# A change to a kernel

A Trainium2 kernel in raw Bass. Each change is traced through the code before it is run; then its result is given, and at the end why.

## The inputs

The reference program's inputs, by name, type and shape:

~~~text
x: float32 [8, 256, 512]
ctx_512: float32 [8, 256, 128]
L0_attn_W_qkv: float32 [512, 4096]
L0_attn_W_z: float32 [512, 2048]
L0_attn_W_b: float32 [512, 16]
L0_attn_W_a: float32 [512, 16]
L0_attn_conv_w: float32 [4096, 4]
L0_attn_dt_bias: float32 [16]
L0_attn_A_log: float32 [16]
L0_attn_norm_weight: float32 [128]
L0_attn_W_out: float32 [2048, 512]
L0_xattn_Wc: float32 [512, 512]
L0_xattn_bc: float32 [512]
L0_ffn_w_gate: float32 [2048, 512]
L0_ffn_w_up: float32 [2048, 512]
L0_ffn_w_down: float32 [512, 2048]
~~~

## The kernel

This version passes the check below. Parts that the changes do not touch are left out, as marked.

~~~python
from contextlib import ExitStack
import concourse.bass as bass
from concourse import mybir
F32 = mybir.dt.float32
F32R = mybir.dt.float32r
F16 = mybir.dt.float16
BF16 = mybir.dt.bfloat16
F8 = mybir.dt.float8e4
I32 = mybir.dt.int32
ALU = mybir.AluOpType
ACT = mybir.ActivationFunctionType
AX_X = mybir.AxisListType.X
P = 128
# ... lines 14 to 16 left out
HK, HV, DK = 8, 16, 128
PAIRS = B // 2
STEPS = HK * PAIRS
W_COLS = 6 * P
TAPS = 4
LEVELS = 6
H = P // 2
HALVES = (slice(0, H), slice(H, P))
# ... lines 25 to 27 left out
def bcast(ap, dim, n):
    u = ap.unsqueeze(dim)
    shape = list(u.shape)
    shape[dim] = n
    return u.to_broadcast(shape)
# ... lines 33 to 39 left out
def prepare(nc, ctx, ident, neg_half, x, W_b, W_a, conv_w, dt_bias, A_log, norm_weight):
    sh = Shared()
    def keep(name, shape, dt):
        return ctx.enter_context(nc.sbuf_tensor(name, shape, dt))
    sh.ident, sh.neg_half = ident, neg_half
    sh.ident16 = keep("ident16", [P, P], F16)
    sh.ones = keep("ones", [P, P], F32)
    sh.mask_ge = keep("mask_ge", [P, P], F32)
    sh.mask_gt = keep("mask_gt", [P, P], F32)
    sh.mask_lt = keep("mask_lt", [P, P], F32)
    sh.ones_r = keep("ones_r", [P, P], F32R)
    sh.mask_lt_r = keep("mask_lt_r", [P, P], F32R)
    sh.join_mask = keep("join_mask", [P, LEVELS, H], F16)
    sh.xn_hi = keep("xn_hi", [P, KT, B * T], F32R)
    sh.xn_lo = keep("xn_lo", [P, KT, B * T], F32R)
    sh.conv_half = keep("conv_half", [P, 4 * HK, TAPS], F32)
    sh.norm_half = keep("norm_half", [P, 1], F32)
    sh.gates = keep("gates", [P, 2 * (STEPS + 1), 16], F32)
    with ExitStack() as st:
        def sb(name, shape, dt):
            return st.enter_context(nc.sbuf_tensor(name, shape, dt))
        def ps(name, shape, dt):
            return st.enter_context(nc.psum_tensor(name, shape, dt))
        def sem(name):
            return st.enter_context(nc.semaphore(name))
# ... lines 65 to 102 left out
        R = TT // 2
        BEFORE = 2
        with nc.Block() as block:
# ... lines 106 to 123 left out
            def _(pool):
# ... lines 125 to 169 left out
                pool.wait_ge(const, 5 + 2 * (LEVELS + 1))
                pool.tensor_copy(sh.ident16[:, :], blocks[:, 0, :]).then_inc(const, 1)
                made = 6 + 2 * (LEVELS + 1)
                for rows in HALVES:
                    pool.wait_ge(const, made)
                    pool.tensor_tensor(sh.join_mask[rows, :, :], blocks[rows, 0:LEVELS, rows], blocks[rows, 1:LEVELS + 1, rows],
                                       ALU.subtract).then_inc(const, 1)
                    pool.wait_ge(const, made + 1)
                    pool.tensor_tensor(sh.join_mask[rows, :, :], sh.join_mask[rows, :, :],
                                       bcast(sh.ident16[rows, rows], 1, LEVELS), ALU.add).then_inc(const, 1)
                    made += 2
            @block.vector
            def _(dve):
# ... lines 183 to 227 left out
                dve.tensor_tensor(y[:, :, :], ps_ba[:, :, HV:], bcast(bias_row[:, :], 1, TT), ALU.add).then_inc(gate_dve, 1)
# ... lines 229 to 250 left out
                dve.tensor_tensor(g[:, :, :], y[:, :, :], bcast(e_alog[:, :], 1, TT), ALU.mult).then_inc(gate_dve, 1)
# ... lines 252 to 267 left out
            def _(pe):
# ... lines 269 to 283 left out
                pe.sem_inc(ba_ps, BEFORE)
# ... lines 285 to 304 left out
            def _(act):
                def copy_turned(i, odd):
                    for k in range(2):
# ... lines 308 to 310 left out
                        act.activation(xn_t[:, odd, k, :], ps_t[k][:, :], ACT.Copy).then_inc(xt_done, 1)
                def copy_gates(i, odd):
                    act.wait_ge(ba_ps, i + 1 + BEFORE)
                    act.activation(ba_t[:, bass.ds(2 * i, 2), :], ps_bat[odd][:, :, :], ACT.Copy).then_inc(ba_done, 1)
                act.sem_inc(ba_done, BEFORE)
# ... lines 316 to 324 left out
                act.activation(beta[:, :, :], ps_ba[:, :, 0:HV], ACT.Tanh, scale=0.5).then_inc(gate_act, 1)
# ... lines 326 to 328 left out
                act.activation(ya[:, :, :], ya[:, :, :], ACT.Exp, scale=-1.0).then_inc(gate_act, 1)
# ... lines 330 to 337 left out
def delta_rule(nc, sh, W_qkv, W_z, out_t):
    with ExitStack() as st:
        def sb(name, shape, dt):
            return st.enter_context(nc.sbuf_tensor(name, shape, dt))
        def ps(name, shape):
            return st.enter_context(nc.psum_tensor(name, shape, F32))
        def sem(name):
            return st.enter_context(nc.semaphore(name))
        N2 = 2 * T
        S = range(2)
# ... lines 348 to 350 left out
        FIRST = 1
# ... lines 352 to 357 left out
        qkv = sb("qkv", [P, 4, N2], F32)
        th = sb("th", [P, 2, N2], F32)
# ... lines 360 to 374 left out
        qk_off = [sb(f"qk_off{s}", [P, P], F32) for s in S]
        a_t = [sb(f"a_t{s}", [P, 4, P], F32) for s in S]
        ia_t = [sb(f"ia_t{s}", [P, 4, P], F32) for s in S]
# ... lines 378 to 383 stand in the diff
        i_less_r = [sb(f"i_less_r{s}", [P, 4, H], F16) for s in S]
        squared = [sb(f"squared{s}", [P, 4, P], F32) for s in S]
        inv_r = [sb(f"inv_r{s}", [P, 4, P], F32R) for s in S]
# ... lines 387 to 394 left out
        o_ss = [sb(f"o_ss{s}", [P, 4], F32) for s in S]
# ... lines 396 to 398 left out
        bank_a = [ps(f"bank_a{s}", [P, 4, P]) for s in S]
        bank_b = [ps(f"bank_b{s}", [P, 4, P]) for s in S]
        bank_c = [ps(f"bank_c{s}", [P, 4, P]) for s in S]
        w_in = [sem(f"w_in{i}") for i in range(RAW)]
        w_hi_done, w_lo_done = sem("w_hi_done"), sem("w_lo_done")
        proj_ps = sem("proj_ps")
        proj_ev = sem("proj_ev")
        conv = sem("conv")
# ... lines 407 to 413 stand in the diff
            return bank[:, 2 * which:2 * which + 2, :].rearrange("p a (h c) -> p (a h) c", h=2)
        kk_ps, qk_ps, d_ps, mask_done = two("kk_ps"), two("qk_ps"), two("d_ps"), two("mask_done")
        kk_done, qk_done, kk_off_done, qk_off_done = two("kk_done"), two("qk_done"), two("kk_off_done"), two("qk_off_done")
        decay_done, a_done, half_done, ia_done = two("decay_done"), two("a_done"), two("half_done"), two("ia_done")
        low_done, quarter_go, attn_done = two("low_done"), sem("quarter_go"), two("attn_done")
        v_ps, v_done, x0_done, t0_ps = two("v_ps"), two("v_done"), two("x0_done"), two("t0_ps")
        r_ps, r_done, x_ps, x_done, t_done = two("r_ps"), two("r_done"), two("x_ps"), two("x_done"), two("t_done")
# ... lines 421 to 423 left out
        o_ps, o0_done, o1_done, oss_done, ovar = two("o_ps"), two("o0_done"), two("o1_done"), two("oss_done"), two("ovar")
        opow, on_done, ot_ps, out_done, out_dma = two("opow"), two("on_done"), two("ot_ps"), two("out_done"), two("out_dma")
        with nc.Block() as zero:
            @zero.sync
            def _(sp):
# ... lines 429 to 431 left out
                for s in S:
                    sp.sem_inc(out_dma[s], 16 * FIRST)
            @zero.tensor
            def _(pe):
                pe.sem_inc(ss_ps, FIRST)
            @zero.scalar
            def _(act):
                for s in S:
                    act.sem_inc(o0_done[s], FIRST)
                act.sem_inc(proj_ev, BANKS)
                act.sem_inc(z_th_done, FIRST)
            @zero.gpsimd
            def _(pool):
# ... lines 445 to 448 left out
                for s in S:
                    pool.memset(o[s][:, :, :], 0.0)
                    pool.memset(inv_r[s][:, :, :].bitcast(F32), 0.0)
                pool.sem_inc(len_done, FIRST)
            @zero.vector
            def _(dve):
                dve.memset(conv_in[:, :, :, :], 0.0)
                for z in (z_raw, z_th):
# ... lines 457 to 462 stand in the diff
                    dve.sem_inc(done, FIRST)
        with nc.Block() as block:
            @block.sync
            def _(sp):
# ... lines 467 to 492 left out
                for s in S:
                    sp.wait_ge(out_dma[s], 16 * (STEPS + 2 + FIRST))
            @block.tensor
            def _(pe):
                def blocks(s):
                    return slice(T * s, T * s + P), slice(T * s + P, T * s + T), slice(T * s, T * s + T)
                def project(n, g, p, first, last):
                    tok = bass.ds(N2 * p, N2)
                    for part in range(first, last):
# ... lines 502 to 508 left out
                        pe.matmul(out, w_hi[:, k, cols], sh.xn_lo[:, k, tok], start=False, stop=False)
                        product = pe.matmul(out, w_hi[:, k, cols], sh.xn_hi[:, k, tok], start=False, stop=(k == KT - 1))
                        if k == KT - 1:
# ... lines 512 to 518 stand in the diff
                        pe.matmul(bank_b[s][:, :, :], sh.mask_lt_r[:, :], g_mask[s][:, 0, :, :], start=False,
                                  stop=True).then_inc(d_ps[s], 1)
                def key_scores(n, made):
# ... lines 522 to 527 stand in the diff
                        pe.matmul(bank_a[s][:, 2, :], k[:, b1], k[:, b1], start=True, stop=True).then_inc(kk_ps[s], 1)
                def query_scores(n):
                    for s in S:
                        b0, b1, both = blocks(s)
                        pe.wait_ge(res_done[s], 2 * n + FIRST)
                        pe.matmul(bank_b[s][:, 0:2, :], qkv[:, 1, b0], qkv[:, 0, both], start=True, stop=True)
                        pe.matmul(bank_b[s][:, 2, :], qkv[:, 1, b1], qkv[:, 0, b1], start=True,
                                  stop=True).then_inc(qk_ps[s], 1)
                def values(n):
                    pe.wait_ge(silu_done, 3 * n + 1)
                    for s in S:
                        pe.wait_ge(qk_off_done[s], n + 1)
                        for hb in range(4):
                            k, e = hb // 2, hb % 2
# ... lines 542 to 557 stand in the diff
                        if l == 0:
                            pe.wait_ge(o1_done[s], n + FIRST)
                        if l == LEVELS - 1:
                            pe.wait_ge(low_done[s], n + 1)
                        pe.sem_inc(quarter_go, 1)
                        for hb in range(4):
                            if l == LEVELS - 1:
                                last = pe.matmul(folded(bank_c[s])[H:, hb, :], a_low[s][0:H, hb, :], inv[s][0:H, hb, :],
                                                 start=True, stop=True)
                            else:
                                for rows in HALVES:
                                    last = pe.matmul(folded(bank_c[s])[rows, hb, :], a_half[s][rows, hb, :],
                                                     inv[s][rows, hb, :], start=True, stop=True)
                        last.then_inc(r_ps[s], 1)
# ... lines 572 to 583 stand in the diff
                                for rows in HALVES:
                                    pe.matmul(folded(bank_a[s])[rows, hb, :], inv_t[s][rows, hb, :],
                                              i_less_r[s][rows, hb, :], start=True, stop=True)
                            for hb in range(4):
                                for rows in HALVES:
                                    last = pe.matmul(folded(bank_a[s], 1)[rows, hb, :], i_less_r[s][rows, hb, :],
                                                     inv_t[s][rows, hb, :], start=True, stop=True)
                        last.then_inc(x_ps[s], 1)
                def solve(n, k, s):
                    if k == 0:
                        pe.wait_ge(v_done[s], n + 1)
                        pe.wait_ge(x_done[s], 2 * n + 2)
                    else:
                        pe.wait_ge(o0_done[s], n + 1 + FIRST)
                        pe.wait_ge(vr_done[s], n + 1)
                    for e in range(2):
                        last = pe.matmul(bank_c[s][:, e, :], inv_r[s][:, 2 * k + e, :], v_r[s][:, e, :],
                                         start=True, stop=True)
                    last.then_inc(w_ps[s], 1)
                def residual(n, k, s, projects):
                    pe.wait_ge(w0_done[s], 2 * n + k + 1)
                    if k == 0:
                        pe.wait_ge(ia_done[s], n + 1)
                        pe.wait_ge(*((decay_done[s], n + 2) if projects else (out_done[s], n + 1)))
# ... lines 608 to 613 left out
                def correct(n, k, s):
                    pe.wait_ge(res_done[s], 2 * n + k + 1 + FIRST)
# ... lines 616 to 624 left out
                def outputs(n, k, s):
                    pe.wait_ge(w_done[s], 2 * n + k + 1)
                    for e in range(2):
                        last = pe.matmul(bank_c[s][:, e, :], attn_t[s][:, 2 * k + e, :], w[s][:, 2 * k + e, :],
                                         start=True, stop=True)
# ... lines 630 to 635 stand in the diff
                    last.then_inc(ss_ps, 1)
                def to_channels(n, behind_values):
                    for s in S:
# ... lines 639 to 645 left out
                def step(n, g, p):
                    projects = p is not None
                    def parts(first, last):
# ... lines 649 to 655 stand in the diff
                    parts(5, 7)
                    level_r(n, 1)
                    values(n)
                    level_x(n, 1)
                    parts(7, 8)
                    level_r(n, 2)
                    parts(8, 9)
# ... lines 663 to 667 left out
                    parts(11, 12)
                    level_r(n, 4)
                    parts(12, 14)
                    level_x(n, 4)
                    parts(14, 16)
                    level_r(n, 5)
# ... lines 674 to 711 stand in the diff
                step(STEPS, None, None)
                to_channels(STEPS + 1, False)
            @block.scalar
            def _(act):
                def tile_copy(n, j):
                    act.wait_ge(proj_ps, TILES * n + j + 1)
                    src = proj[j % BANKS][:, :]
                    if j < 4:
                        by_batch = src.rearrange("p (b t) -> p b t", b=2)
                        act.wait_ge(conv, CONVS * n + FIRST)
                        act.activation(conv_in[:, j, :, TAPS - 1:], by_batch, ACT.Copy)
                        act.wait_ge(*((qk_ps[1], n + 1) if j < 2 else (v_ps[1], n + 1)))
                        act.activation(qkv[:, j, :].rearrange("p (b t) -> p b t", b=2), by_batch, ACT.Copy,
                                       scale=taps[:, j, TAPS - 1:]).then_inc(proj_ev, 1)
                    else:
                        act.wait_ge(z_done, n + 1 + FIRST)
                        act.activation(z_raw[:, j - 4, :], src, ACT.Copy).then_inc(proj_ev, 1)
# ... lines 729 to 742 stand in the diff
                        if used is not None:
                            act.wait_ge(attn_done[s], used)
                        act.activation(decay[s][:, :, :], bank_b[s][:, :, :], ACT.Exp).then_inc(decay_done[s], 1)
                def key_off(n, used):
                    for s in S:
                        act.wait_ge(kk_done[s], n + 1)
# ... lines 749 to 759 stand in the diff
                        act.wait_ge(v_ps[s], n + 1)
                        act.activation(v_r[s][:, :, :], bank_b[s][:, 0:2, :], ACT.Copy, scale=k_len[:, 2 * s:2 * s + 1])
                        act.activation(v[s][:, 0:2, :], bank_b[s][:, 0:2, :], ACT.Copy, scale=k_len[:, 2 * s:2 * s + 1])
                        act.activation(v[s][:, 2:4, :], bank_b[s][:, 2:4, :], ACT.Copy,
                                       scale=k_len[:, 2 * s + 1:2 * s + 2]).then_inc(v_done[s], 1)
                def step(n, project, next_g):
                    act.wait_ge(conv, CONVS * n + FIRST)
                    act.wait_ge(ss_ps, n + FIRST)
                    act.activation(th[:, :, :], qkv[:, 2:4, :], ACT.Tanh).then_inc(th_done, 1)
# ... lines 769 to 812 stand in the diff
                            act.activation(w[s][:, 2 * k:2 * k + 2, :], bank_c[s][:, 0:2, :],
                                           ACT.Copy).then_inc(w0_done[s], 1)
                    w_copy(0)
                    if project:
                        tile_copy(n, 3)
                        if next_g is not None:
                            split(next_g, 3)
                        tile_copy(n, 4)
                    for s in S:
                        act.wait_ge(o_ps[s], 2 * n + 1)
                        act.activation(o[s][:, 0:2, :], bank_c[s][:, 0:2, :], ACT.Copy).then_inc(o0_done[s], 1)
                    for s in S:
                        act.wait_ge(v2_done[s], n + 1)
                        act.activation(v_r[s][:, :, :], v[s][:, 2:4, :], ACT.Copy).then_inc(vr_done[s], 1)
                    for s in S:
                        for e in range(2):
                            last = act.activation(o_off[s][:, e, :], bank_b[s][:, 2 + e, :], ACT.Copy,
                                                  scale=gate_off[:, s, e:e + 1])
                        last.then_inc(off_done[s], 1)
                    w_copy(1)
                    if project:
                        key_off(n + 1, n + 1)
# ... lines 835 to 855 stand in the diff
                    at = 2 * k + j if j < 2 else CONVS // 4 * j + k
                    out = qkv[:, j, :].rearrange("p (b t) -> p b t", b=2)
                    if k == 0:
                        dve.wait_ge(proj_ev, TILES * n + j + 1 + BANKS)
                    else:
                        dve.wait_ge(conv, CONVS * n + (at - 1 if j < 2 else at) + FIRST)
                    dve.scalar_tensor_tensor(out=out, in0=conv_in[:, j, :, k:k + T], scalar=taps[:, j, k:k + 1], in1=out,
                                             op0=ALU.mult, op1=ALU.add).then_inc(conv, 1)
                def silu(n, i):
                    tiles, places = (slice(2, 4), slice(0, 2)) if i == 0 else (slice(i - 1, i), slice(i - 1, i))
                    dve.wait_ge(th_done, 2 * n + (1 if i == 0 else 2))
                    dve.scalar_tensor_tensor(out=qkv[:, tiles, :], in0=th[:, places, :], scalar=1.0, in1=qkv[:, tiles, :],
                                             op0=ALU.add, op1=ALU.mult).then_inc(silu_done, 1)
# ... lines 869 to 873 left out
                def variances(n):
                    for s in S:
                        dve.wait_ge(oss_done[s], n + 1)
# ... lines 877 to 880 left out
                def gated(n):
                    dve.wait_ge(z_done, n + FIRST)
                    for s in S:
                        dve.wait_ge(ot_ps[s], n + 1)
                        dve.wait_ge(out_dma[s], 16 * (n + FIRST))
# ... lines 886 to 888 left out
                def z_gate(n):
                    dve.wait_ge(z_th_done, n + FIRST)
# ... lines 891 to 894 left out
                def key_gate(n):
                    dve.wait_ge(ss_ps, n + FIRST)
                    dve.tensor_scalar(sumsq[:, :], bank_a[0][:, 3, 0:8], EPS, None, ALU.add).then_inc(ss_done, 1)
                    dve.wait_ge(ss_done, n)
                    dve.reciprocal(k_inv[:, :], sumsq[:, 4:8]).then_inc(inv_done, 1)
                    dve.wait_ge(inv_done, n)
                    dve.tensor_tensor(gate[:, :, :].rearrange("p s (k e) -> p s k e", k=2),
                                      sh.gates[:, bass.ds(2 * n, 2), 0:4].rearrange("p s (k e) -> p s k e", k=2),
                                      bcast(k_inv[:, :].rearrange("p (s k) -> p s k", k=2), 3, 2),
                                      ALU.mult).then_inc(gate_done, 1)
                def off_gate(n):
# ... lines 906 to 908 left out
                    dve.tensor_tensor(gate_off[:, :, 2:4], sh.gates[:, bass.ds(2 * n, 2), 6:8],
                                      bcast(k_inv[:, :].rearrange("p (s k) -> p s k", k=2)[:, :, 0], 2, 2),
                                      ALU.mult).then_inc(gate_done, 1)
                    for s in S:
                        dve.wait_ge(ovar[s], n)
                    dve.tensor_copy(q_eps_last[:, :], q_eps[:, :]).then_inc(eps_done, 1)
                    dve.wait_ge(eps_done, 2 * n - 1)
                    dve.tensor_scalar(q_eps[:, :], sumsq[:, 0:4], float(DK) * EPS, None, ALU.mult).then_inc(eps_done, 1)
                def key_diagonal(n, s):
                    dve.wait_ge(kk_ps[s], n + 1)
                    dve.tensor_tensor(kk_diag[s][:, :, :], bank_a[s][:, 0:3:2, :], bcast(sh.mask_gt[:, :], 1, 2),
                                      ALU.mult).then_inc(kk_done[s], 1)
                def matrix(n, s, used):
                    dve.wait_ge(kk_done[s], n + 1)
                    dve.wait_ge(decay_done[s], n + 1)
                    if used is not None:
                        dve.wait_ge(gate_done, 2 * used - 1)
                        dve.wait_ge(ia_done[s], used)
                        dve.wait_ge(low_done[s], used)
                    for hb in range(4):
                        last = dve.scalar_tensor_tensor(out=a_t[s][:, hb, :], in0=decay[s][:, hb, :],
# ... lines 930 to 935 stand in the diff
                                                 bcast(sh.ident[rows, rows], 1, 4), ALU.add)
                    last.then_inc(half_done[s], 1)
                    dve.wait_ge(half_done[s], n + 1)
# ... lines 939 to 944 stand in the diff
                                          ALU.mult).then_inc(qk_done[s], 1)
                    silu(n, 0)
                    def attention(s):
                        dve.wait_ge(qk_done[s], n + 1)
                        for hb in range(4):
                            last = dve.scalar_tensor_tensor(out=attn_t[s][:, hb, :], in0=decay[s][:, hb, :],
                                                            scalar=gate[:, s, hb:hb + 1], in1=qk_diag[s][:, hb // 2, :],
                                                            op0=ALU.mult, op1=ALU.mult)
                        last.then_inc(attn_done[s], 1)
                    def taps_of(*which):
                        if project:
                            for j, k in which:
                                tap(n, j, k)
                    for l in range(LEVELS):
                        for s in S:
                            dve.wait_ge(r_ps[s], LEVELS * n + l + 1)
# ... lines 961 to 963 left out
                            else:
                                dve.tensor_tensor(i_less_r[s][:, :, :], folded(bank_c[s]),
                                                  bcast(sh.join_mask[:, l + 1, :], 1, 4), ALU.mult).then_inc(r_done[s], 1)
# ... lines 967 to 972 left out
                        if l == 2:
                            taps_of((1, 0), (0, 1))
                        if l == 3:
                            taps_of((1, 1), (0, 2), (1, 2))
                        if l == 4:
                            gated(n)
                            if project:
                                silu(n, 1)
# ... lines 981 to 987 stand in the diff
                        for s in S:
                            dve.wait_ge(aw_ps[s], 2 * n + k + 1)
                            dve.tensor_tensor(resid[s][:, 0:2, :], v[s][:, 2 * k:2 * k + 2, :], bank_b[s][:, 0:2, :],
                                              ALU.subtract).then_inc(res_done[s], 1)
                    def add_correction(k, s):
# ... lines 993 to 1003 stand in the diff
                        add_correction(0, s)
                        dve.wait_ge(w_done[s], 2 * n + 1)
                        for e in range(2):
                            last = dve.tensor_scalar(w_decayed[s][:, e, :], w[s][:, e, :], gate_off[:, s, 2 + e:3 + e], None,
# ... lines 1008 to 1016 stand in the diff
                            last = dve.scalar_tensor_tensor(out=v[s][:, 2 + e, :], in0=bank_b[s][:, e, :],
# ... lines 1018 to 1040 stand in the diff
                for j in range(TILES):
                    split(j, j + 1)
# ... lines 1043 to 1048 stand in the diff
                    dve.tensor_copy(taps[:, 0:2, :], by_kind[:, :, bass.ds(g, 1), :].rearrange("p a h j -> p a (h j)"))
                    dve.tensor_copy(taps[:, 2:4, :], sh.conv_half[:, bass.ds(2 * HK + 2 * g, 2), :])
                    dve.drain()
# ... lines 1052 to 1055 left out
                for s in S:
                    dve.wait_ge(ovar[s], STEPS + 1)
                dve.wait_ge(eps_done, 2 * STEPS)
                dve.tensor_copy(q_eps_last[:, :], q_eps[:, :]).then_inc(eps_done, 1)
                dve.wait_ge(eps_done, 2 * STEPS + 1)
# ... lines 1061 to 1063 left out
            def _(pool):
                def normalise(n):
                    for s in S:
                        pool.wait_ge(ovar[s], n + 1)
                        pool.tensor_tensor(o_scale[s][:, :], o_var[s][:, :], sh.neg_half[:, 0:4], ALU.pow).then_inc(opow[s], 1)
                    for s in S:
# ... lines 1070 to 1081 stand in the diff
                        if used is not None:
                            pool.wait_ge(aw_ps[s], used)
                        pool.tensor_tensor(ia_t[s][:, :, :], a_t[s][:, :, :], bcast(sh.ident[:, :], 1, 4),
                                           ALU.add).then_inc(ia_done[s], 1)
# ... lines 1086 to 1100 stand in the diff
                        step(PAIRS * g + p, True)
                step(STEPS, False)
                normalise(STEPS + 1)
        clear_semaphores(nc, w_in[0], out_dma[1])
def attend(nc, ident, neg_half, x, ctx_in, out_t, W_out, Wc, bc, w_gate, w_up, w_down, x2_dram, xq_dram, wq_dram):
    HEADS, GROUPS, HD = 16, 4, 32
# ... lines 1107 to 1117 left out
    with ExitStack() as st:
        def sb(name, shape, dt):
            return st.enter_context(nc.sbuf_tensor(name, shape, dt))
        def sem(name):
            return st.enter_context(nc.semaphore(name))
        def two(name):
            return [sem(f"{name}{u}") for u in U]
# ... lines 1125 to 1178 left out
        wo_in = [sem(f"wo_in{i}") for i in range(4)]
        wo_hi_done, wo_lo_done = sem("wo_hi_done"), sem("wo_lo_done")
        wc_in, wc_ps, wc_t_done, wc_hi_done, wc_done = (sem("wc_in"), sem("wc_ps"), sem("wc_t_done"), sem("wc_hi_done"),
                                                        sem("wc_done"))
        k_zero, ctx_k_in, ctx_v_in, rep_done, k_ps, k_done = (sem("k_zero"), sem("ctx_k_in"), sem("ctx_v_in"),
                                                              sem("rep_done"), sem("k_ps"), sem("k_done"))
        o_in, o_hi_done, o_lo_done, o_used = two("o_in"), two("o_hi_done"), two("o_lo_done"), sem("o_used")
# ... lines 1186 to 1197 left out
        wq_in, wq_dma = [sem(f"wq_in{i}") for i in range(RAW)], two("wq_dma")
        wq_blocks, wq_scaled, wq_steps, wq_round, wq_done = (sem("wq_blocks"), sem("wq_scaled"), sem("wq_steps"),
                                                             sem("wq_round"), sem("wq_done"))
# ... lines 1201 to 1205 left out
        with nc.Block() as block:
            @block.sync
            def _(sp):
# ... lines 1209 to 1226 left out
                def load_chunk(b, i):
# ... lines 1228 to 1230 left out
                    if i < 4:
                        rows = (w_gate, w_up)[i // 2].rearrange("(n p) d -> n p d", p=P)
# ... lines 1233 to 1326 left out
            def _(pe):
                PIECES = 4 * KE // 2
                def project(b, first, last):
# ... lines 1330 to 1351 left out
                def keys(b, half):
# ... lines 1353 to 1357 left out
                    for i in range(2):
                        for k in range(2):
                            rows = k_rep[:, k, 2 * half + i, :, :].rearrange("p j d -> p (j d)")
# ... lines 1361 to 1459 left out
            def _(act):
# ... lines 1461 to 1476 left out
                def keys(b, half):
# ... lines 1478 to 1480 left out
                    for j in range(PER):
                        rows = slice(HD * j, HD * j + HD)
# ... lines 1483 to 1766 left out
            def _(pool):
                pool.memset(k_blocks[:, :, :, :], 0.0).then_inc(k_zero, 1)
                def scale(b, u):
# ... lines 1770 to 1849 left out
def feed_forward(nc, ident_f32, x2_dram, xq_dram, wq_dram, out):
    I = 4 * D
# ... lines 1852 to 1859 left out
    with ExitStack() as st:
        def sb(name, shape, dt):
            return st.enter_context(nc.sbuf_tensor(name, shape, dt))
        def sem(name):
            return st.enter_context(nc.semaphore(name))
# ... lines 1865 to 1892 left out
        g_ps, silu_done, in_done = sem("g_ps"), sem("gsilu_done"), sem("in_done")
        i_blocks, i8_done, iq_done = sem("i_blocks"), [two(f"i8_done{u}") for u in U], sem("iq_done")
        iq_ps, iqt_done = two("iq_ps"), two("iqt_done")
        d_ps, y_done = sem("dn_ps"), sem("y_done")
# ... lines 1897 to 2167 left out
~~~

## The check

Each version is built for the chip and then run in the instruction-level simulator with its race detector on. The run must end, and the outputs must be finite and agree with the reference within bounds. A version can fail by a data race, a semaphore race, a deadlock, NaN or inf, wrong values, a read of memory that it has not written, or a refusal by the build. The simulator fills memory that was never written with NaN and refuses most reads of bytes that still belong to an earlier tile. The race detector takes semaphore waits and drains, with what follows from them, as order. Queue order serves between TensorE's matmuls and transposes, except in the row-tile case below; on another engine it does not order a compute instruction's write after an earlier compute instruction's read, whatever the distance. It also counts as data races, when nothing orders them, two engines on one PSUM bank and 32-partition quadrant, reads included; two matmuls from different row tiles of one tiling mode into one bank and quadrant; and two Pool instructions in which different Q7 cores both read or both write the same 16 partitions, the cores being counted from each operand's start partition. A wait on an engine's compute instruction covers its earlier compute instructions. Most reads of SBUF or PSUM bytes last written under another tensor's name are refused, padding included.

## Change 1, to the kernel above

~~~diff
--- before.py
+++ after.py
@@ -378,6 +378,7 @@
         attn_t = [sb(f"attn_t{s}", [P, 4, P], F32) for s in S]
         a_half = [sb(f"a_half{s}", [P, 4, H], F16) for s in S]
         a_low = [sb(f"a_low{s}", [P, 4, H], F16) for s in S]
+        g_cols = sb("g_cols", [P, 2, 8], F32)
         g_mask = [sb(f"g_mask{s}", [P, 2, 4, P], F32R) for s in S]
         inverse = [sb(f"inverse{s}", [P, 2, 4, H], F16) for s in S]
         inv, inv_t = ([inverse[s][:, which, :, :] for s in S] for which in range(2))
@@ -407,7 +408,7 @@
         th_done, silu_done = sem("th_done"), sem("silu_done")
         sq_done, ss_ps, ss_done, len_done = sem("sq_done"), sem("ss_ps"), sem("ss_done"), sem("len_done")
         z_th_done, z_done = sem("z_th_done"), sem("z_done")
-        inv_done, gate_done, eps_done = sem("inv_done"), sem("gate_done"), sem("eps_done")
+        inv_done, gate_done, eps_done, cols_done = sem("inv_done"), sem("gate_done"), sem("eps_done"), sem("cols_done")
         def two(name):
             return [sem(f"{name}{s}") for s in S]
         def folded(bank, which=0):
@@ -457,6 +458,7 @@
                     dve.memset(z[:, :, :], 0.0)
                 dve.memset(gate[:, :, :], 0.0)
                 dve.memset(gate_off[:, :, :], 0.0)
+                dve.memset(g_cols[:, :, :], 0.0)
                 dve.memset(q_eps[:, :], 1.0)
                 dve.memset(q_eps_last[:, :], 1.0)
                 for done in (conv, z_done, *o1_done, *res_done):
@@ -512,7 +514,7 @@
                             product.then_inc(proj_ps, 1)
                 def decay_sums(n, free):
                     for s in S:
-                        pe.wait_ge(mask_done[s], 2 * n + 2)
+                        pe.wait_ge(mask_done[s], n + 1)
                         if free is not None:
                             pe.wait_ge(out_done[s], free)
                         pe.matmul(bank_b[s][:, :, :], sh.mask_lt_r[:, :], g_mask[s][:, 1, :, :], start=True, stop=False)
@@ -522,6 +524,8 @@
                     if made is not None:
                         pe.wait_ge(silu_done, made)
                     for s in S:
+                        if made is not None:
+                            pe.wait_ge(x_done[s], 2 * n)
                         b0, b1, both = blocks(s)
                         k = qkv[:, 1, :]
                         pe.matmul(bank_a[s][:, 0:2, :], k[:, b0], k[:, both], start=True, stop=True)
@@ -542,16 +546,15 @@
                             at = T * s + P * k
                             last = pe.transpose(bank_b[s][:, hb, :], qkv[:, 2 + e, at:at + P], sh.ident[:, :])
                         last.then_inc(v_ps[s], 1)
-                def first_inverse(n):
-                    for s in S:
-                        pe.wait_ge(x0_done[s], n + 1)
-                        pe.wait_ge(kk_off_done[s], n + 1)
-                        pe.sem_inc(quarter_go, 1)
-                        for hb in range(4):
-                            for rows in HALVES:
-                                last = pe.transpose(bank_a[s][rows, 0, :].bitcast(F16)[:, H * hb:H * hb + H],
-                                                    inv_t[s][rows, hb, :], sh.ident16[rows, rows])
-                        last.then_inc(t0_ps[s], 1)
+                def first_inverse(n, s):
+                    pe.wait_ge(x0_done[s], n + 1)
+                    pe.wait_ge(kk_off_done[s], n + 1)
+                    pe.sem_inc(quarter_go, 1)
+                    for hb in range(4):
+                        for rows in HALVES:
+                            last = pe.transpose(bank_a[s][rows, 0, :].bitcast(F16)[:, H * hb:H * hb + H],
+                                                inv_t[s][rows, hb, :], sh.ident16[rows, rows])
+                    last.then_inc(t0_ps[s], 1)
                 def level_r(n, l):
                     for s in S:
                         pe.wait_ge(t_done[s], LEVELS * n + l + 1)
@@ -572,12 +575,20 @@
                 def level_x(n, l):
                     for s in S:
                         pe.wait_ge(r_done[s], LEVELS * n + l + 1)
-                        if l == LEVELS - 1:
-                            pe.wait_ge(x_done[s], 2 * n + 1)
                         pe.sem_inc(quarter_go, 1)
                         if l == LEVELS - 1:
                             for hb in range(4):
-                                last = pe.matmul(folded(bank_a[s], 1)[0:H, hb, :], i_less_r[s][H:, hb, :], inv_t[s][H:, hb, :],
+                                last = pe.matmul(folded(bank_c[s])[0:H, hb, :], i_less_r[s][H:, hb, :], inv[s][H:, hb, :],
+                                                 start=True, stop=True)
+                        elif l == LEVELS - 2:
+                            up, low = HALVES
+                            for hb in range(4):
+                                pe.matmul(folded(bank_a[s])[up, hb, :], inv_t[s][up, hb, :], i_less_r[s][up, hb, :],
+                                          start=True, stop=True)
+                                pe.matmul(folded(bank_a[s])[low, hb, :], i_less_r[s][low, hb, :], inv_t[s][low, hb, :],
+                                          start=True, stop=True)
+                            for hb in range(4):
+                                last = pe.matmul(folded(bank_a[s], 1)[up, hb, :], i_less_r[s][up, hb, :], inv_t[s][up, hb, :],
                                                  start=True, stop=True)
                         else:
                             for hb in range(4):
@@ -630,6 +641,7 @@
                     last.then_inc(o_ps[s], 1)
                 def sums_of_squares(n):
                     pe.wait_ge(sq_done, n + 1)
+                    pe.wait_ge(x_done[0], 2 * n + 1)
                     for c in range(8):
                         last = pe.matmul(bank_a[0][:, 3, c:c + 1], th[:, c // 4, P * (c % 4):P * (c % 4) + P], sh.ones[:, 0:1],
                                          start=True, stop=True)
@@ -649,7 +661,11 @@
                         if projects:
                             project(n, g, p, first, last)
                     query_scores(n)
-                    parts(0, 4)
+                    parts(0, 2)
+                    first_inverse(n, 0)
+                    parts(2, 3)
+                    first_inverse(n, 1)
+                    parts(3, 4)
                     level_r(n, 0)
                     parts(4, 5)
                     level_x(n, 0)
@@ -674,38 +690,36 @@
                     if projects:
                         decay_sums(n + 1, n + 1)
                     level_x(n, 5)
-                    parts(16, 18)
-                    for s in S:
-                        solve(n, 0, s)
+                    parts(16, 17)
                     if projects:
                         sums_of_squares(n)
-                        key_scores(n + 1, 3 * n + 3)
+                    for s in S:
+                        solve(n, 0, s)
+                    parts(17, 18)
                     for s in S:
                         residual(n, 0, s, projects)
                     parts(18, 19)
                     for s in S:
                         correct(n, 0, s)
-                    parts(19, 20)
+                    if projects:
+                        key_scores(n + 1, 3 * n + 3)
                     for s in S:
                         outputs(n, 0, s)
                         between(n, s)
+                    parts(19, 20)
+                    for s in S:
+                        solve(n, 1, s)
                     parts(20, 21)
                     for s in S:
-                        solve(n, 1, s)
-                    parts(21, 22)
-                    for s in S:
                         residual(n, 1, s, projects)
-                    parts(22, 23)
+                    parts(21, 23)
                     for s in S:
                         correct(n, 1, s)
                     parts(23, 24)
                     for s in S:
                         outputs(n, 1, s)
-                    if projects:
-                        first_inverse(n + 1)
                 decay_sums(0, None)
                 key_scores(0, None)
-                first_inverse(0)
                 with pe.Fori(0, HK) as g:
                     with pe.Fori(0, PAIRS) as p:
                         step(PAIRS * g + p, g, p)
@@ -729,14 +743,22 @@
                 def split(g, j):
                     act.wait_ge(w_in[j % RAW], 16 * (TILES // RAW * g + j // RAW + 1))
                     act.activation(w_hi[:, :, P * j:P * j + P], w_raw[j % RAW][:, :, :], ACT.Copy).then_inc(w_hi_done, 1)
-                def squares(n):
-                    for s in S:
-                        act.wait_ge(o0_done[s], n + FIRST)
-                        act.wait_ge(o1_done[s], n + FIRST)
+                def squares(n, s):
+                    act.wait_ge(o0_done[s], n + FIRST)
+                    act.wait_ge(o1_done[s], n + FIRST)
+                    for hb in range(4):
+                        last = act.activation(squared[s][:, hb, :], o[s][:, hb, :], ACT.Square,
+                                              accum_out=o_ss[s][:, hb:hb + 1])
+                    last.then_inc(oss_done[s], 1)
+                def mask_gates(n, s, copied):
+                    if copied is not None:
+                        act.wait_ge(cols_done, copied)
+                        act.wait_ge(d_ps[s], copied)
+                    for i in range(2):
                         for hb in range(4):
-                            last = act.activation(squared[s][:, hb, :], o[s][:, hb, :], ACT.Square,
-                                                  accum_out=o_ss[s][:, hb:hb + 1])
-                        last.then_inc(oss_done[s], 1)
+                            last = act.activation(g_mask[s][:, i, hb, :], sh.mask_ge[:, :], ACT.Copy,
+                                                  scale=g_cols[:, s, 4 * i + hb:4 * i + hb + 1])
+                    last.then_inc(mask_done[s], 1)
                 def decays(n, used):
                     for s in S:
                         act.wait_ge(d_ps[s], n + 1)
@@ -749,11 +771,10 @@
                         if used is not None:
                             act.wait_ge(yz_ps[s], used)
                         act.activation(kk_off[s][:, :], bank_a[s][:, 1, :], ACT.Copy).then_inc(kk_off_done[s], 1)
-                def inverse_turned(n):
-                    for s in S:
-                        act.wait_ge(t0_ps[s], n + 1)
-                        act.activation(inv[s].rearrange("p h c -> p (h c)"),
-                                       bank_a[s][:, 0, :].bitcast(F16), ACT.Copy).then_inc(t_done[s], 1)
+                def inverse_turned(n, s):
+                    act.wait_ge(t0_ps[s], n + 1)
+                    act.activation(inv[s].rearrange("p h c -> p (h c)"),
+                                   bank_a[s][:, 0, :].bitcast(F16), ACT.Copy).then_inc(t_done[s], 1)
                 def value_copies(n):
                     act.wait_ge(len_done, n + FIRST)
                     for s in S:
@@ -769,44 +790,51 @@
                     for s in S:
                         act.wait_ge(qk_done[s], n + 1)
                         act.activation(qk_off[s][:, :], bank_b[s][:, 1, :], ACT.Copy).then_inc(qk_off_done[s], 1)
-                    squares(n)
+                    for s in S:
+                        inverse_turned(n, s)
+                        squares(n, s)
                     if project:
                         tile_copy(n, 0)
                     for l in range(LEVELS):
+                        if project and l == LEVELS - 1:
+                            decays(n + 1, n + 1)
                         for s in S:
                             act.wait_ge(x_ps[s], LEVELS * n + l + 1)
-                            x = folded(bank_a[s], 1)
                             if l < LEVELS - 2:
                                 act.activation(inverse[s][:, :, :, :].rearrange("p w h c -> p (w h c)"),
                                                bank_a[s][:, :, :].rearrange("p a c -> p (a c)"),
                                                ACT.Copy).then_inc(t_done[s], 1)
                             elif l == LEVELS - 2:
                                 act.activation(inv[s], folded(bank_a[s]), ACT.Copy).then_inc(t_done[s], 1)
-                                act.activation(inv_t[s][H:, :, :], x[H:, :, :], ACT.Copy)
-                                for rows in HALVES:
-                                    last = act.activation(inv_r[s][rows, :, rows], x[rows, :, :], ACT.Copy)
-                                last.then_inc(x_done[s], 1)
                             else:
-                                act.activation(inv_r[s][0:H, :, H:], x[0:H, :, :], ACT.Copy).then_inc(x_done[s], 1)
+                                act.activation(inv_r[s][0:H, :, H:], folded(bank_c[s])[0:H, :, :],
+                                               ACT.Copy).then_inc(x_done[s], 1)
                         if l == 0:
                             for s in S:
                                 act.wait_ge(a_done[s], n + 1)
                                 act.activation(a_low[s][0:H, :, :], a_t[s][0:H, :, H:], ACT.Copy).then_inc(low_done[s], 1)
                         if l == 1:
                             value_copies(n)
+                        if l == LEVELS - 2:
+                            for s in S:
+                                act.activation(inv_r[s][0:H, :, 0:H], folded(bank_a[s], 1)[0:H, :, :], ACT.Copy)
+                                act.activation(inv_r[s][H:, :, H:], folded(bank_a[s])[H:, :, :],
+                                               ACT.Copy).then_inc(x_done[s], 1)
                         if project:
                             if l in (1, 3):
                                 tile_copy(n, 1 + l // 2)
+                            if l == 2:
+                                for s in S:
+                                    mask_gates(n + 1, s, n + 1)
                             if l == 3:
                                 act.wait_ge(conv, CONVS * n + CONVS // 2 + FIRST)
                                 act.wait_ge(silu_done, 3 * n + 1)
                                 act.activation(th[:, :, :], qkv[:, 0:2, :], ACT.Tanh).then_inc(th_done, 1)
+                            if l == LEVELS - 2:
+                                act.wait_ge(silu_done, 3 * n + 3)
+                                act.activation(th[:, :, :], qkv[:, 0:2, :], ACT.Square).then_inc(sq_done, 1)
                             if next_g is not None and l in (0, 1, 5):
                                 split(next_g, l if l < 2 else 2)
-                    if project:
-                        decays(n + 1, n + 1)
-                        act.wait_ge(silu_done, 3 * n + 3)
-                        act.activation(th[:, :, :], qkv[:, 0:2, :], ACT.Square).then_inc(sq_done, 1)
                     def w_copy(k):
                         for s in S:
                             act.wait_ge(w_ps[s], 4 * n + 2 * k + 1)
@@ -835,21 +863,22 @@
                         tile_copy(n, 5)
                         act.wait_ge(proj_ev, TILES * n + TILES + BANKS)
                         act.activation(z_th[:, :, :], z_raw[:, :, :], ACT.Tanh, scale=0.5).then_inc(z_th_done, 1)
-                        inverse_turned(n + 1)
                     if next_g is not None:
                         for j in (4, 5):
                             split(next_g, j)
                 for j in range(TILES):
                     split(0, j)
+                for s in S:
+                    mask_gates(0, s, None)
                 decays(0, None)
                 key_off(0, None)
-                inverse_turned(0)
                 with act.Fori(0, HK) as g:
                     with act.Fori(0, PAIRS - 1) as p:
                         step(PAIRS * g + p, True, None)
                     step(PAIRS * g + PAIRS - 1, True, g + 1)
                 step(STEPS, False, None)
-                squares(STEPS + 1)
+                for s in S:
+                    squares(STEPS + 1, s)
             @block.vector
             def _(dve):
                 def tap(n, j, k):
@@ -930,6 +959,7 @@
                                                         scalar=gate[:, s, hb:hb + 1], in1=kk_diag[s][:, hb // 2, :],
                                                         op0=ALU.mult, op1=ALU.mult)
                     last.then_inc(a_done[s], 1)
+                def first_factors(n, s):
                     dve.wait_ge(a_done[s], n + 1)
                     for rows in HALVES:
                         last = dve.tensor_tensor(a_half[s][rows, :, :], a_t[s][rows, :, rows],
@@ -939,6 +969,9 @@
                     dve.tensor_tensor(inv_t[s], a_half[s][:, :, :], bcast(sh.join_mask[:, 0, :], 1, 4),
                                       ALU.mult).then_inc(x0_done[s], 1)
                 def step(n, project, next_g):
+                    if project:
+                        dve.wait_ge(mask_done[1], n + 1)
+                        dve.tensor_copy(g_cols[:, :, :], sh.gates[:, bass.ds(2 * n + 2, 2), 8:16]).then_inc(cols_done, 1)
                     for s in S:
                         dve.wait_ge(qk_ps[s], n + 1)
                         dve.tensor_tensor(qk_diag[s][:, :, :], bank_b[s][:, 0:3:2, :], bcast(sh.mask_ge[:, :], 1, 2),
@@ -981,7 +1014,7 @@
                                 silu(n, 2)
                         if l == 5:
                             z_gate(n)
-                            taps_of((2, 0))
+                            taps_of((2, 0), (2, 1))
                         if next_g is not None and l in (2, 3):
                             split(l - 2, TILES * next_g + l - 1)
                     def take_residual(k):
@@ -993,11 +1026,8 @@
                         dve.wait_ge(w_ps[s], 4 * n + 2 * k + 2)
                         wk = w[s][:, 2 * k:2 * k + 2, :]
                         dve.tensor_tensor(wk, wk, bank_c[s][:, 0:2, :], ALU.add).then_inc(w_done[s], 1)
-                    if project:
-                        for s in S:
-                            key_diagonal(n + 1, s)
                     take_residual(0)
-                    taps_of((2, 1))
+                    taps_of((2, 2))
                     if next_g is not None:
                         split(2, TILES * next_g + 3)
                     for s in S:
@@ -1008,9 +1038,9 @@
                                                      ALU.mult)
                         last.then_inc(wd_done[s], 1)
                     if project:
+                        for s in S:
+                            key_diagonal(n + 1, s)
                         key_gate(n + 1)
-                        taps_of((2, 2))
-                        matrix(n + 1, 0, n + 1)
                     for s in S:
                         dve.wait_ge(yz_ps[s], n + 1)
                         for e in range(2):
@@ -1018,23 +1048,28 @@
                                                             scalar=gate_off[:, s, e:e + 1], in1=v[s][:, 2 + e, :],
                                                             op0=ALU.mult, op1=ALU.add)
                         last.then_inc(v2_done[s], 1)
+                    if project:
+                        matrix(n + 1, 0, n + 1)
                     taps_of((3, 0))
                     if next_g is not None:
                         split(3, TILES * next_g + 4)
+                    take_residual(1)
+                    if project:
+                        first_factors(n + 1, 0)
+                    for s in S:
+                        add_correction(1, s)
+                    taps_of((3, 1))
                     if project:
                         matrix(n + 1, 1, n + 1)
-                    take_residual(1)
-                    taps_of((3, 1))
-                    for s in S:
-                        add_correction(1, s)
-                    taps_of((3, 2))
-                    if project:
                         off_gate(n + 1)
                     for s in S:
                         dve.wait_ge(o_ps[s], 2 * n + 2)
                         dve.wait_ge(off_done[s], n + 1)
                         dve.tensor_tensor(o[s][:, 2:4, :], bank_c[s][:, 0:2, :], o_off[s][:, :, :],
                                           ALU.subtract).then_inc(o1_done[s], 1)
+                    if project:
+                        first_factors(n + 1, 1)
+                    taps_of((3, 2))
                     if next_g is not None:
                         for j in (4, 5):
                             split(j, TILES * next_g + j + 1)
@@ -1043,6 +1078,7 @@
                 for s in S:
                     key_diagonal(0, s)
                     matrix(0, s, None)
+                    first_factors(0, s)
                 with dve.Fori(0, HK) as g:
                     dve.wait_ge(conv, CONVS * PAIRS * g + FIRST)
                     by_kind = sh.conv_half[:, 0:2 * HK, :].rearrange("p (a h) j -> p a h j", a=2)
@@ -1070,12 +1106,6 @@
                         pool.wait_ge(opow[s], n + 1)
                         pool.tensor_tensor(o[s][:, :, :], o[s][:, :, :], bcast(o_scale[s][:, :], 2, P),
                                            ALU.mult).then_inc(on_done[s], 1)
-                def mask_gates(n):
-                    for s in S:
-                        for i in range(2):
-                            g_cols = sh.gates[:, bass.ds(2 * n + s, 1), 8 + 4 * i:12 + 4 * i].rearrange("p a h -> p (a h)")
-                            pool.tensor_tensor(g_mask[s][:, i, :, :], bcast(sh.mask_ge[:, :], 1, 4), bcast(g_cols, 2, P),
-                                               ALU.mult).then_inc(mask_done[s], 1)
                 def with_identity(n, used):
                     for s in S:
                         pool.wait_ge(a_done[s], n + 1)
@@ -1086,15 +1116,11 @@
                 def step(n, project):
                     normalise(n)
                     if project:
-                        for s in S:
-                            pool.wait_ge(d_ps[s], n + 1)
-                        mask_gates(n + 1)
                         pool.wait_ge(ss_done, n + 1)
                         for s in S:
                             pool.wait_ge(v_done[s], n + 1)
                         pool.tensor_tensor(k_len[:, :], sumsq[:, 4:8], pos_half[:, :], ALU.pow).then_inc(len_done, 1)
                         with_identity(n + 1, 2 * n + 2)
-                mask_gates(0)
                 with_identity(0, None)
                 with pool.Fori(0, HK) as g:
                     with pool.Fori(0, PAIRS) as p:
~~~

### Trace

1. Hunks in order.
 - g_cols [P,2,8] F32 (64 bytes per partition), semaphore cols_done, and a memset in the zero block.
 - decay_sums waits mask_done n+1 instead of 2n+2.
 - key_scores waits x_done 2n.
 - first_inverse and inverse_turned become per-s and move from the end of step n-1 into step n.
 - level_x: level 5 goes to bank_c, level 4 writes mixed halves.
 - sums_of_squares waits x_done[0] and moves ahead of solve; key_scores moves after correct(n,0); parts shift.
 - ACT: mask_gates arrives from Pool; decays and Square move earlier; inv_r copies change.
 - DVE: g_cols copy, first_factors split from matrix, key_diagonal later, taps moved.
 - Pool: mask_gates and its d_ps waits removed.

2. Mask counts. ACT's mask_gates increments mask_done[s] once, on its eighth activation: 1 from the prelude, n+2 after step n. decay_sums(0) waits 1 and decay_sums(n+1) waits n+2. The counts agree. DVE in step n waits `mask_done[1], n+1`, then copies and raises cols_done to n+1; mask_gates(n+1,s,n+1) waits exactly that. Step 0: 1, then cols_done 1. At step STEPS project is False on both engines, so nothing waits.

3. Is g_mask overwritten while PE reads it? `act.wait_ge(d_ps[s], copied)` with n+1 is the increment of decay_sums(n), whose two matmuls read it. Closed. The g_cols overwrite follows both s of mask_gates(n), since mask_done[1] covers ACT's earlier reads.

4. First contents: mask_gates(0) reads the zeros of the memset, separated by the block end. Step 0 is the priming step: gate is memset to 0 as well, and gates index 2 enters with key_gate(1). Decay there becomes exp(0)=1 and is multiplied by a zero gate. The writes to sh.gates rows 0 and 1 are not printed. The slice `2*n+2, 2` by 8:16 has shape [P,2,8], and 4*i+hb matches the old 8+4i. Copy with a [P,1] fp32 scale is a legal ACT form.

5. Does level 4 still give the right matrices? Let inv=X, inv_t=X^T, Y=i_less_r. Upper bank_a half 0 gets XY; lower half 0 gets Y^T X^T; upper half 1 gets Y^T X^T. The copy puts XY in inv's upper rows and its transpose in inv's lower rows. level_r(5) uses only inv[0:H]. level_x(5) needs the transpose on H:, formerly in inv_t[H:], now in inv[H:]. inv_r takes half 1 above and half 0 below, both transposed, as before. The stale lower half 1 has no reader. Equal values.

6. bank_c in level 5: rows H: of the operands write partitions 0:H, where level_r(4) wrote from row tile 0. Different row tiles of one tiling mode in one bank and quadrant must be ordered. `r_done[s], LEVELS*n+l+1` = 6n+6 follows DVE's wait on level_r(5), which covers level_r(4). ACT reads after x_ps; solve(n,0) waits x_done 2n+2. inv[H:] is ready because level_r(5) waited t_done 6n+6: one from inverse_turned, five from levels 0 to 4.

7. bank_a after level 4. sums_of_squares writes bank_a[0] slot 3 while ACT may still copy inv_r? x_done[0] reaches 2n+1 on the second of those copies, so the added wait covers both. key_scores(n+1) waits x_done 2n+2 for each s. PE writes bank_a next in first_inverse(n+1,s), after kk_off_done n+2 (ACT's read) and x0_done n+2, which on DVE follows key_diagonal and key_gate.

8. Can key_gate on DVE and key_off on ACT read bank_a[0] together? key_off(n+1) waits only kk_done and yz_ps itself. But ACT already waited `v2_done[s], n+1` for the v_r copy, and DVE issues v2 after key_gate in the new order; that wait covers it. This ordering rests on v2 staying behind key_gate.

9. th: Square at l=4 waits silu_done 3n+3, after both silu reads. Next Tanh waits ss_ps n+1+FIRST. Does l=4 stall? silu(n,2) follows gated(n) in DVE's l=4; PE issues to_channels before level_r(4) by elimination of the printed lines, though its call is left out. decay_sums' out_done wait, ahead of level_x(5), needs the same.

10. decays before level 5 on ACT: PE issues decay_sums(n+1) ahead of level_x(5), needing mask_done n+2 (ACT l=2) and out_done n+1 (DVE l=4). No cycle. The decay buffer: attn_done n+1 covers matrix and attention reads. bank_b is next written by residual, which waits decay_done n+2.

11. Tail cycle check. PE: solve 0, residual 0, correct 0, key_scores, outputs, between, parts(19,20), solve 1. ACT: w_copy(0), tile 3, tile 4 (needs parts(19,20)), then o copies. Would between need o0_done, which lies behind tile 4? Its body is left out; it fills bank_b, while bank_c's reuse is guarded in solve by o0_done. Nothing printed makes it wait on ACT's o copy. DVE: w_decayed precedes key_diagonal, so wd_done does not hang on kk_ps. v2 then frees solve 1. Tile 5 begins in parts(20,21), after tile 3 is copied out in ACT's order.

12. Moved DVE writes. first_factors writes inv_t and a_half after take_residual(1), whose aw_ps lies behind all level reads on PE. gate is written after aw_ps, which follows decay_done and hence attn_done. gate_off is rewritten after add_correction(1), downstream of v2_done and of ACT's w_copy(1), which follows the o_off reads. The tap order is unchanged, so the conv counts hold.

13. Pool's removed d_ps waits guarded g_mask only; k_len has v_done and ia_t has aw_ps. inverse_turned writes inv after t0_ps, behind level_x(n-1,5) on PE. cols_done is made between w_in and out_dma, inside the cleared range.

14. Forecast: no fault was found in the printed lines. The riskiest access is key_gate's read of bank_a[0] beside key_off, closed by `act.wait_ge(v2_done[s], n + 1)`; the residue is the unseen body of between. The change is expected to pass.

Verdict before the run: it passes the check (chance of passing: 82 in 100).

### Result

The version failed with a data race.

~~~text
PsumBankConflict: PSUM bank conflict (core 0): PE WRITE(bank_b0) and the earlier Activation READ(bank_b0) both use PSUM bank 4, partitions 0-31, and nothing orders them: the earlier instruction is Activation instruction #54 and engine PE is only synchronized with Activation instructions through #53.
Prior Instruction I-2029 : ACT Activation wait:S[d_ps0]>=1 out=[dt.float32@decay0_set:[[512, 128], [1, 512]]] in=[dt.float32@bank_b0_set:[[512, 128], [1, 512]], 0, 1, 0] func=ActivationFunctionType.Exp  update:S[decay_done0]++1
Current Instruction I-970 :  PE Matmult wait:S[res_done0]>=R[PE_tmp_967] out=[dt.float32@bank_b0_set:[[512, 128], [1, 256]]] in=[dt.float32@qkv_set:[[2048, 128], [1, 256]], dt.float32@qkv_set+512:[[2048, 128], [1, 128]]] start_tensor_calc=True stop_tensor_calc=True tile_size=(128, 128) tile_position=(0, 0) 
~~~

## Trying a fix

PE instruction I-970, the first matmul of `query_scores(0)` behind the wait on `res_done0`, writes bank_b0. Activation instruction #54, the Exp of `decays(0, None)`, reads that bank, and PE knows Activation only through #53. `res_done` reaches FIRST in the zero block, so its wait is void at n = 0. Before the change, `first_inverse(0)` stood ahead of the loop; its wait for `kk_off_done` covered `decays(0)`, which ACT issues before `key_off(0)`. The change moved it behind `query_scores`. In later steps `residual(n, 0, s, projects)` waits `decay_done[s], n + 2`, so only the first entry is open, for both s. A repair must order both Exp reads before the bank writes; waiting for `decay_done[s], n + 1` at the write does this and keeps the moved transposes.

~~~diff
--- before.py
+++ after.py
@@ -535,4 +535,5 @@
                         b0, b1, both = blocks(s)
                         pe.wait_ge(res_done[s], 2 * n + FIRST)
+                        pe.wait_ge(decay_done[s], n + 1)
                         pe.matmul(bank_b[s][:, 0:2, :], qkv[:, 1, b0], qkv[:, 0, both], start=True, stop=True)
                         pe.matmul(bank_b[s][:, 2, :], qkv[:, 1, b1], qkv[:, 0, b1], start=True,
~~~

`decay_done[s]` rises once in the prelude and once per projecting step, so it reaches n + 1 before step n, the step STEPS included. The next increment depends on a later `decay_sums` of PE, so it is ordered after the wait. ACT needs nothing from `query_scores(0)` to finish `decays(0)`, so no cycle arises. The remaining risk is a second fault in the reordered tail, whose `between` is left out. Chance of passing: 84 in 100.

The patched version passed the check.

The run confirms that the added wait closes the reported race and that no second fault shows in the check; the patched version was not run on a chip. The patch cures the fault. It gives up no part of the change, and `query_scores(0)` loses only the overlap that was the race. After the first entry the wait is already met. Waits for `decay_done[s]` at 1 after `key_scores(0, None)` would serve as well, untried here.

## Why change 1 failed

A semaphore raised in advance orders nothing at the count already given. At n = 0 `pe.wait_ge(res_done[s], 2 * n + FIRST)` asks only for what the zero block gave, so it says nothing of ACT. Before the change, PE's wait on `kk_off_done` protected these lines, and so did the one on `x0_done`, through DVE.

A chip would be exposed too: the Trainium skill's PSUM page says that a TensorE write and a ScalarE read on one bank and quadrant at once raise a collision error, with wrong data mostly read (not run).

The trace in hindsight. Step 10 stopped short, at the in-step case: "bank_b is next written by residual, which waits decay_done n+2". That holds after the `decay_sums(n + 1)` inside a step. It is false for `decay_sums(0, None)` in the prelude, whose next `bank_b` writer on PE is `query_scores(0)`.

Step 1 recorded that `first_inverse` moved into step n, but no step listed the waits that left the prelude with it; step 13 looked at removed waits only for Pool, and only at those inside its step. The removed line `first_inverse(0)` carried `pe.wait_ge(kk_off_done[s], n + 1)` and `pe.wait_ge(x0_done[s], n + 1)`. Both put PE behind the first `Exp`, the second through DVE's `dve.wait_ge(decay_done[s], n + 1)` in `matrix`. Tracing the prelude into the first trip of PE would have shown the gap.

The trace's riskiest access, `key_gate` beside `key_off`, was not the one reported; its closing through `v2_done` stands, and the patched version passes with it unchanged.

To carry over. When a block with waits is moved from a prelude or step end to behind other work, list which earlier accesses those waits covered and check the instructions now ahead of it on the first trip, where pre-incremented semaphores such as `res_done` order nothing at the count already given.
